# A change to a kernel

A Trainium2 kernel in Tile for eight cores. Each change is traced through the code before it is run; then its result is given, and at the end why.

## The inputs

From the reference program:

~~~python
kernel_name = 'mk_macaron_d1_jaxref_r4_f051a0'
~~~

The reference program's inputs, by name, type and shape, before any split over the cores:

~~~text
L0_attn_x: bfloat16 [1, 2048, 512]
L0_attn_wq: bfloat16 [512, 512]
L0_attn_wk: bfloat16 [512, 128]
L0_attn_wv: bfloat16 [512, 128]
L0_attn_wo: bfloat16 [512, 512]
L0_ffn_router_w: bfloat16 [8, 512]
L0_ffn_w1: bfloat16 [8, 512, 256]
L0_ffn_w2: bfloat16 [8, 512, 256]
L0_ffn_w3: bfloat16 [8, 256, 512]
~~~

## The kernel

This version passes the check below.

~~~python
import math
import ml_dtypes
import numpy as np
from concourse import bass, mybir
F = mybir.dt.float32
B = mybir.dt.bfloat16
AF = mybir.ActivationFunctionType
AL = mybir.AluOpType
ENG = mybir.EngineType
T, D, QH, KVH, HD, G = 2048, 512, 16, 4, 32, 4
NE, DFF = 8, 256
NC_ = 8
TOK = T // NC_
P = 128
GROUPS = [list(range(8))]
EPS = 1e-5
SAFE = 60.0
def input_shard_spec():
    return {}
def _tables():
    freqs = 1.0 / 10000.0 ** (np.arange(0, HD, 2, dtype=np.float32) / HD)
    t = np.arange(T, dtype=np.float32)
    ang = t[:, None] * freqs[None, :]
    cos = np.tile(np.cos(ang), (1, 2))
    sin = np.tile(np.sin(ang), (1, 2))
    cs = np.zeros((NC_, P, 2 * TOK + 17), np.float32)
    for c in range(NC_):
        tok = 8 * np.arange(TOK) + c
        cs[c, :, :TOK] = np.tile(cos[tok].T, (4, 1))
        cs[c, :, TOK:2 * TOK] = np.tile(sin[tok].T, (4, 1))
        p = np.arange(P)
        tk = 8 * (p % 16) + p // 16
        tq = 8 * np.arange(16) + c
        cs[c, :, 2 * TOK:-1] = (tk[:, None] <= tq[None, :])
        cs[c, :, -1] = c
    rot = np.zeros((P, 2 * P + 4), np.float32)
    rot[:, :P] = np.eye(P)
    for g in range(4):
        for d in range(16):
            rot[g * 32 + d + 16, P + g * 32 + d] = -1.0
            rot[g * 32 + d, P + g * 32 + d + 16] = 1.0
        rot[g * 32:g * 32 + 32, 2 * P + g] = 1.0
    bf = ml_dtypes.bfloat16
    return cs.astype(bf), rot.astype(bf)
def kernel(tc, ins, outs):
    nc = tc.nc
    out = outs[0]
    x = ins["L0_attn_x"]
    cs_np, rot_np = _tables()
    cs_d = nc.inline_tensor(cs_np, name="rope_mask_tables")
    rot_d = nc.inline_tensor(rot_np, name="rot_ident")
    pid = nc.sync.partition_id()
    from contextlib import ExitStack
    with ExitStack() as es:
        cst = es.enter_context(tc.sbuf_pool(name="cst", bufs=1))
        wk_ = es.enter_context(tc.sbuf_pool(name="wrk", bufs=2))
        gd = es.enter_context(tc.sbuf_pool(name="gd", bufs=1))
        ps = es.enter_context(tc.psum_pool(name="ps", bufs=1))
        xr = x[0].rearrange("(j r) d -> r j d", r=NC_)
        xin = [cst.tile([P, D], B, name=f"xin{t}") for t in range(2)]
        w1 = [cst.tile([P, 4, DFF], B, name=f"w1_{e}") for e in range(NE)]
        w2 = [cst.tile([P, 4, DFF], B, name=f"w2_{e}") for e in range(NE)]
        w3 = [cst.tile([P, 2, D], B, name=f"w3_{e}") for e in range(NE)]
        src = [(w1, "L0_ffn_w1"), (w2, "L0_ffn_w2"), (w3, "L0_ffn_w3")]
        def load_w(eng, i, e):
            tl, nm = src[i]
            eng.dma_start(out=tl[e][:], in_=ins[nm][e].rearrange("(k p) f -> p k f", p=P))
        ri = cst.tile([P, 2 * P + 4], B, name="ri")
        rw = cst.tile([NE, D], B, name="rw")
        load_w(nc.scalar, 0, 0)
        nc.scalar.dma_start(out=ri[:], in_=rot_d[:, :])
        nc.scalar.dma_start(out=rw[:], in_=ins["L0_ffn_router_w"][:, :])
        for t in range(2):
            nc.sync.dma_start(out=xin[t][:], in_=xr[bass.ds(pid, 1), t * P:(t + 1) * P, :].rearrange("o p d -> (o p) d"))
        load_w(nc.sync, 1, 0)
        load_w(nc.sync, 2, 0)
        for e in range(1, NE):
            for i in range(3):
                load_w(nc.sync, i, e)
        wk = cst.tile([P, 4, P], B, name="wk")
        nc.sync.dma_start(out=wk[:], in_=ins["L0_attn_wk"].rearrange("(p k) f -> p k f", p=P))
        wv = cst.tile([P, 4, P], B, name="wv")
        nc.sync.dma_start(out=wv[:], in_=ins["L0_attn_wv"].rearrange("(p k) f -> p k f", p=P))
        cs = cst.tile([P, 2 * TOK + 17], B, name="cs")
        nc.sync.dma_start(out=cs[:], in_=cs_d[bass.ds(pid, 1), :, :].rearrange("o p d -> (o p) d"))
        wq = cst.tile([P, 4, D], B, name="wq")
        nc.sync.dma_start(out=wq[:], in_=ins["L0_attn_wq"].rearrange("(p k) f -> p k f", p=P))
        wo = cst.tile([P, 4, D], B, name="wo")
        nc.sync.dma_start(out=wo[:], in_=ins["L0_attn_wo"].rearrange("(k p) f -> p k f", p=P))
        es.enter_context(tc.manual_schedule(engines={ENG.PE, ENG.Activation, ENG.DVE, ENG.Pool}))
        ident = ri[:, 0:P]
        rotm = ri[:, P:2 * P]
        gsum = ri[:, 2 * P:]
        mtile = lambda name, shape=(P, 512), dt=F: ps.tile(list(shape), dt, name=name, tag="m", bufs=2)
        nhalf = cst.tile([P, 1], F, name="nhalf")
        nc.gpsimd.memset(nhalf[:], -0.5)
        t8 = []
        for t in range(2):
            q_ = cst.tile([P, 8], F, name=f"t8_{t}")
            nc.vector.memset(q_[:], 3.0e38)
            t8.append(q_)
        warm = cst.tile([P, D], B, name="warm")
        nc.vector.memset(warm[:], 0.0)
        def keep_warm(n):
            wps = mtile("wps")
            for i in range(n):
                nc.tensor.matmul(wps[:], warm[:, 0:P], warm, start=True, stop=True)
        keep_warm(11)
        KTa = cst.tile([P, 2, 8, NC_, 16], B, name="KT")
        KT = [KTa[:, t] for t in range(2)]
        VW = KVH * (HD + 1) + KVH
        VAa = cst.tile([P, 2, 8, VW], B, name="VA")
        VA = [VAa[:, t] for t in range(2)]
        ev = [cst.tile([P, 2, NC_, 256], B, name=f"ev{t}") for t in range(2)]
        cc = es.enter_context(tc.collective(
            replica_groups=GROUPS, shared_outs=[a[:] for a in [KTa, VAa] + ev], sems=6))
        scopy, vcopy, pcopy = nc.scalar.copy, nc.vector.tensor_copy, nc.gpsimd.tensor_copy
        class Norm:
            def __init__(self, src):
                self.src = src
                self.mv = wk_.tile([P, 2], F, name="mv", tag="mv")
                self.ve = wk_.tile([P, 1], F, name="ve", tag="ve")
            def bn(self):
                self.st = wk_.tile([P, 6], F, name="st", tag="st")
                nc.vector.bn_stats(self.st[:], self.src)
                return self
            def aggr(self):
                nc.vector.bn_aggr(self.mv[:], self.st[:])
                nc.vector.tensor_scalar_add(self.ve[:], self.mv[:, 1:2], EPS)
                return self
            def stats(self):
                return self.bn().aggr()
            def rstd(self):
                self.rs = wk_.tile([P, 1], F, name="rs", tag="rs")
                nc.gpsimd.tensor_tensor(self.rs[:], self.ve[:], nhalf[:], op=AL.pow)
                return self
            def scale(self):
                self.xn = wk_.tile([P, D], B, name="xn", tag="xn")
                nc.vector.tensor_scalar(self.xn[:], self.src, self.mv[:, 0:1], self.rs[:], op0=AL.subtract, op1=AL.mult)
                return self
        def transpose_to(dst, xn, eng, eng2=None, strided=False):
            tp = mtile("tp", (P, 4, P), B)
            for k in range(4):
                nc.tensor.transpose(tp[:, k, :], xn[:, k::4] if strided else xn[:, k * P:(k + 1) * P], ident)
            if eng2:
                eng(dst[:, 0:2], tp[:, 0:2])
                eng2(dst[:, 2:4], tp[:, 2:4])
            else:
                eng(dst, tp[:])
        def router_logits(t, xnT):
            lg = mtile("lg", (P, NE))
            for k in range(4):
                nc.tensor.matmul(lg[:], xnT[:, k, :], rwT[:, k, :], start=(k == 0), stop=(k == 3))
            l = wk_.tile([P, NE], F, name="l", tag="l")
            nc.vector.tensor_copy(l[:], lg[:])
            return l
        def router_weights(t, l):
            m8 = wk_.tile([P, 8], F, name="m8", tag="m8")
            nc.vector.max(m8[:], l[:])
            mid = wk_.tile([P, 1], F, name="mid", tag="mid")
            nc.vector.tensor_scalar(mid[:], m8[:, 0:1], m8[:, 1:2], -0.5, op0=AL.add, op1=AL.mult)
            th = wk_.tile([P, NE], F, name="th", tag="th")
            nc.scalar.activation(th[:], l[:], AF.Tanh, bias=mid[:], scale=1.0)
            nc.vector.tensor_copy(t8[t][:, 0:2], m8[:, 0:2])
            r = wk_.tile([P, NE], F, name="r", tag="r")
            nc.vector.match_replace(r[:], t8[t][:], l[:], -3.0e38)
            sel = wk_.tile([P, NE], F, name="sel", tag="sel")
            nc.vector.tensor_tensor(sel[:], r[:], l[:], op=AL.not_equal)
            c0 = wk_.tile([P, NE], F, name="c0", tag="c0")
            nc.vector.scalar_tensor_tensor(c0[:], th[:], 1.0, sel[:], op0=AL.add, op1=AL.mult)
            c = wk_.tile([P, NE], B, name="c", tag="c")
            nc.vector.tensor_scalar(c[:], c0[:], 0.25, None, op0=AL.mult)
            return c
        def router_bcast(c, cb, eng, eng2=None):
            for h in range(2):
                cp = mtile("cp", (P, 4, P))
                for e in range(4):
                    nc.tensor.matmul(cp[:, e, :], c[:, 4 * h + e:4 * h + e + 1].to_broadcast([P, P]), ident, start=True, stop=True)
                (eng2 if h and eng2 else eng)(cb[:, 4 * h:4 * h + 4, :], cp[:])
        done = {}
        class Expert:
            def __init__(self, e, xnT, cb, tag):
                n = self.n = P
                self.e, self.xnT, self.cb = e, xnT, cb
                if len(tag) == 2:
                    self.gv = [ps.tile([P, 2, n], F, name="gv", tag=k, bufs=2)[:] for k in tag]
                else:
                    gv = ps.tile([P, 2, 2, n], F, name="gv", tag=tag, bufs=2)
                    self.gv = [gv[:, i] for i in range(2)]
            def mms(self, i, w):
                for f in range(2):
                    for k in range(4):
                        nc.tensor.matmul(self.gv[i][:, f, :], w[:, k, f * P:(f + 1) * P], self.xnT[:, k, :], start=(k == 0), stop=(k == 3))
            def mm(self, i):
                self.mms(i, (w1, w2)[i][self.e])
                return self
            def project(self):
                return self.mm(0).mm(1).silu()
            def silu(self):
                return self.tanh().gate()
            def tanh(self):
                self.th = wk_.tile([P, 2, self.n], F, name="fth", tag="fth", bufs=3)
                nc.scalar.activation(self.th[:], self.gv[0], AF.Tanh, scale=0.5)
                return self
            def gate(self):
                self.u = wk_.tile([P, 2, self.n], B, name="fu", tag="fu", bufs=4)
                nc.vector.scalar_tensor_tensor(self.u[:], self.th[:], 1.0, self.gv[0], op0=AL.add, op1=AL.mult)
                return self
            def combine(self):
                n = self.n
                uc = wk_.tile([P, 2, n], B, name="fuc", tag="fuc", bufs=3)
                nc.vector.tensor_mul(uc[:], self.u[:], self.cb.unsqueeze(1).to_broadcast([P, 2, n]))
                self.h = wk_.tile([P, 2, n], B, name="fh", tag="fh", bufs=12)
                nc.vector.scalar_tensor_tensor(self.h[:], uc[:], 0.5, self.gv[1], op0=AL.mult, op1=AL.mult)
                return self
            def all(self):
                return self.project().combine()
            def down(self, accs):
                e, i = self.e, done.setdefault(id(accs), [0, accs])
                n = D // len(accs)
                for q, a in enumerate(accs):
                    self.down_part(a, slice(q * n, q * n + n), i[0])
                i[0] += 1
            def down_part(self, a, c, i):
                for f in range(2):
                    nc.tensor.matmul(a, self.h[:, f, :], w3[self.e][:, f, c], start=(i == 0 and f == 0), stop=(i == NE - 1 and f == 1))
        def ptile(name, tag, bufs=2):
            return ps.tile([P, D], F, name=name, tag=tag, bufs=bufs)
        xnTj = [cst.tile([P, 4, P], B, name=f"xnTj{t}") for t in range(2)]
        cbj = [cst.tile([P, NE, P], B, name=f"cbj{t}") for t in range(2)]
        def ffn1(e, t, tag="s"):
            return Expert(e, xnTj[t][:], cbj[t][:, e, :], tag)
        n0, n1 = [Norm(xin[t][:]) for t in range(2)]
        n0.stats().rstd()
        n1.bn()
        n0.scale()
        n1.aggr().rstd()
        rwT = cst.tile([P, 4, NE], B, name="rwT")
        rps = mtile("rps", (P, 4, NE), B)
        for k in range(4):
            nc.tensor.transpose(rps[:, k, :], rw[:, k * P:(k + 1) * P], ri[0:NE, 0:NE])
        nc.scalar.copy(rwT[:], rps[:])
        transpose_to(xnTj[0][:], n0.xn, vcopy)
        n1.scale()
        l0 = router_logits(0, xnTj[0][:])
        c0 = router_weights(0, l0)
        queue = [ffn1(0, 0).mm(0)]
        transpose_to(xnTj[1][:], n1.xn, scopy)
        queue[0].mm(1).silu()
        queue.append(ffn1(1, 0).project())
        router_bcast(c0, cbj[0][:], vcopy, scopy)
        queue.append(ffn1(2, 0, "o").mm(0).mm(1))
        pd = []
        for kb in range(8):
            t_ = cst.tile([P, 4, 4, P], B, name=f"pd{kb}")
            if kb:
                nc.gpsimd.memset(t_[:, :, :, 0:16 * kb], 0.0)
            pd.append(t_)
        vb = [cst.tile([P, VW], B, name=f"vb{t}") for t in range(2)]
        vbh = [vb[t][:, 0:KVH * (HD + 1)].rearrange("p (g d) -> p g d", g=4) for t in range(2)]
        for t in range(2):
            nc.gpsimd.memset(vb[t][:], 1.0)
        one4 = cst.tile([4, P], B, name="one4")
        nc.gpsimd.memset(one4[:], 1.0)
        qza = cst.tile([P, 2, 4, 4, P], B, name="qz")
        qz = [qza[:, t] for t in range(2)]
        for t in range(2):
            nc.gpsimd.memset(qz[t], 0.0)
        x1 = [cst.tile([P, D], F, name=f"x1_{t}") for t in range(2)]
        xnT2 = [cst.tile([P, 4, P], B, name=f"xnT2_{t}") for t in range(2)]
        for ex in queue[:2]:
            ex.combine()
        queue[2].silu().combine()
        queue.append(ffn1(3, 0, "m").all())
        c1 = router_weights(1, router_logits(1, xnTj[1][:]))
        b0 = ffn1(0, 1, "o").project()
        acc1 = [[ptile(f"acc1{t}", "o")[:]] for t in range(2)]
        queue.append(ffn1(4, 0).all())
        queue.pop(0).down(acc1[0])
        queue.append(ffn1(5, 0).all())
        queue.pop(0).down(acc1[0])
        router_bcast(c1, cbj[1][:], scopy)
        queue.pop(0).down(acc1[0])
        bq = [b0.combine()]
        queue.pop(0).down(acc1[0])
        for e in range(6, NE):
            queue.append(ffn1(e, 0).all())
            queue.pop(0).down(acc1[0])
        bq.append(ffn1(1, 1).all())
        def ffn1_b(e, tag="s"):
            bq.append(ffn1(e, 1, tag).all())
            bq.pop(0).down(acc1[1])
        while queue:
            queue.pop(0).down(acc1[0])
        nc.vector.tensor_add(x1[0][:], acc1[0][0], xin[0][:])
        nA = Norm(x1[0][:]).stats().rstd().scale()
        wkr = cst.tile([P, 4, KVH, 2, HD // 2], B, name="wkr")
        wkv = wk[:].rearrange("p k (g i d) -> p k g i d", g=4, i=2)
        for k in range(4):
            nc.gpsimd.tensor_scalar_mul(wkr[:, k, :, 0, :], wkv[:, k, :, 1, :], -1.0)
            nc.gpsimd.tensor_copy(wkr[:, k, :, 1, :], wkv[:, k, :, 0, :])
        ffn1_b(2)
        ffn1_b(3, "m")
        wqp = cst.tile([P, 4, 4, KVH, HD], B, name="wqp")
        for k in range(4):
            (scopy if k < 2 else nc.gpsimd.tensor_copy)(wqp[:, k, :, :, :], wq[:, k, :].rearrange("p (g h d) -> p h g d", g=4, h=4))
        kT = [cst.tile([P, P], B, name=f"kT{t}") for t in range(2)]
        qT = [cst.tile([P, 4, P], B, name=f"qT{t}") for t in range(2)]
        def cos_sin(t):
            return cs[:, t * P:(t + 1) * P], cs[:, TOK + t * P:TOK + (t + 1) * P]
        def kv(t):
            X = xnT2[t]
            cosb, sinb = cos_sin(t)
            pk = ps.tile([P, 3, P], F, name="pk", tag="m", bufs=2)
            for i in range(3):
                for k in range(4):
                    if i == 2:
                        nc.tensor.matmul(pk[:, 2, :], X[:, k, :], wv[:, k, :], start=(k == 0), stop=(k == 3))
                    else:
                        w = wk[:, k, :] if i == 0 else wkr[:, k].rearrange("p g i d -> p (g i d)")
                        nc.tensor.matmul(pk[:, i, :], w, X[:, k, :], start=(k == 0), stop=(k == 3))
            ka = wk_.tile([P, P], F, name="ka", tag="ka")
            kb_ = wk_.tile([P, P], F, name="kb", tag="kb")
            nc.scalar.copy(vbh[t][:, :, 0:HD], pk[:, 2, :].rearrange("p (g d) -> p g d", g=4))
            nc.vector.tensor_mul(ka[:], pk[:, 0, :], cosb)
            nc.vector.tensor_mul(kb_[:], pk[:, 1, :], sinb)
            nc.vector.tensor_add(kT[t][:], ka[:], kb_[:])
            box["n"] = cc.remote_dma_broadcast_einops(KT[t], kT[t][:], remote_sem=cc.sems[t], repeat="R p (k j) -> S p k R j", sizes={"k": 8})
            nc.vector.tensor_mul(k2[t][:], kT[t][:], kT[t][:])
        k2 = [cst.tile([P, P], B, name=f"k2_{t}") for t in range(2)]
        box = {}
        def v_send(t, eng):
            nps = mtile("nps", (P, 4))
            nc.tensor.matmul(nps[:], k2[t][:], gsum, start=True, stop=True)
            eng(vb[t][:, KVH * (HD + 1):], nps[:])
            n = box["n"] + cc.remote_dma_broadcast_einops(VA[t], vb[t][:], remote_sem=cc.sems[t], repeat="R (k j) f -> S (R j) k f", sizes={"k": 8})
            cc.wait_inc(cc.sems[t], n, acquire=[KT[t], VA[t]])
        def q_proj_part(t, pq, hs):
            for h in hs:
                for k in range(4):
                    nc.tensor.matmul(pq[:, h, :], wqp[:, k, h].rearrange("p g d -> p (g d)"), xnT2[t][:, k, :], start=(k == 0), stop=(k == 3))
        def q_copy(pq, eng):
            qb = wk_.tile([P, 4, P], B, name="qb", tag="qb", bufs=1)
            eng(qb[:], pq[:])
            return qb
        def q_proj(t, eng):
            pq = ps.tile([P, 4, P], F, name="pq", tag="m", bufs=2)
            q_proj_part(t, pq, range(4))
            return q_copy(pq, eng)
        def q_cos(t, qb, eng):
            a = wk_.tile([P, 4, P], B, name="ra", tag="ra", bufs=1)
            eng.tensor_mul(a[:], qb[:], cos_sin(t)[0].unsqueeze(1).to_broadcast([P, 4, P]))
            return a
        def q_rope(t, qb, a):
            sinb = cos_sin(t)[1]
            pr = ps.tile([P, 4, P], F, name="pr", tag="m", bufs=2)
            nc.tensor.matmul(pr[:], rotm, qb[:], start=True, stop=True)
            b_ = wk_.tile([P, 4, P], B, name="rb", tag="rb", bufs=1)
            nc.vector.tensor_mul(b_[:], pr[:], sinb.unsqueeze(1).to_broadcast([P, 4, P]))
            nc.vector.tensor_add(qT[t][:], a[:], b_[:])
        def q_spread(t, engs):
            for g in range(4):
                rows = slice(32 * g, 32 * g + 32)
                engs[g](qz[t][rows, g], qT[t][rows])
        qm = cst.tile([4, 2], F, name="qm")
        dg4 = cst.tile([4, 2, 4], B, name="dg4")
        qg = cst.tile([P, 2, KVH], F, name="qg")
        sb = cst.tile([P, 24], F, name="sb")
        fx = cst.tile([P, 24], F, name="fx")
        mx = cst.tile([P, 2], B, name="mx")
        safe = cst.tile([1, 2], mybir.dt.int32, name="safe")
        q2 = xnTj
        def q_squares(t, qb, eng):
            eng.tensor_mul(q2[t][:], qb[:], qb[:])
        def q_max(t):
            nq = mtile("nq", (4, D))
            nc.tensor.matmul(nq[:], gsum, q2[t][:], start=True, stop=True)
            nc.vector.tensor_reduce(qm[:, t:t + 1], nq[:], axis=mybir.AxisListType.X, op=AL.max)
            nc.vector.tensor_scalar(dg4[:, t], ident[0:4, 0:4], qm[:, t:t + 1], None, op0=AL.mult)
        def q_bcast(t):
            qp = mtile("qp", (P, 4))
            nc.tensor.matmul(qp[:], one4[:], dg4[:, t], start=True, stop=True)
            nc.vector.tensor_copy(qg[:, t], qp[:])
        def key_bounds(c, k, t):
            pr = wk_.tile([P, 8, KVH], F, name="kpr", tag="kpr")
            nc.vector.tensor_mul(pr[:], VA[k][:, :, KVH * (HD + 1):], qg[:, t].unsqueeze(1).to_broadcast([P, 8, KVH]))
            nc.vector.tensor_reduce(sb[:, c], pr[:], axis=mybir.AxisListType.X, op=AL.max)
            nc.vector.tensor_scalar(fx[:, c], sb[:, c], SAFE * SAFE * HD, 1.0 / math.sqrt(HD), op0=AL.is_le, op1=AL.mult)
        def bound_max(t):
            nc.vector.tensor_reduce(mx[:, t:t + 1], sb[:, 8 * t:8 + 16 * t], axis=mybir.AxisListType.X, op=AL.max)
        def bound(t):
            mp = mtile("mp", (1, P), B)
            nc.tensor.transpose(mp[:], mx[:, t:t + 1], ident)
            m2 = wk_.tile([1, 1], F, name="m2", tag="m2")
            nc.vector.tensor_reduce(m2[:], mp[:], axis=mybir.AxisListType.X, op=AL.max)
            nc.vector.tensor_scalar(safe[:, t:t + 1], m2[:], SAFE * SAFE * HD, None, op0=AL.is_le)
        def guard(t):
            ok = nc.values_load(safe[0:1, t:t + 1], min_val=0, max_val=1)
            with tc.If(ok < 1):
                guarded(t)
        def guarded(t):
            f1 = lambda name, n=1: gd.tile([P, n], F, name=name)
            ws = wk_.tile([P, 1024], F, name="gw", tag="pt", bufs=4)
            io, ss, thr = ws[:, 0:512], ws[:, 512:1024], f1("thr", 4)
            m, m1, rd, oa = f1("gm"), f1("gm1"), f1("grd"), f1("goa", HD + 1)
            neg, pp, pT = [pd[i][:].rearrange("p g h n -> p (g h n)")[:, 0:512] for i in (1, 2, 3)]
            nc.gpsimd.iota(io, pattern=[[128, 4], [1, 8], [8, 16]], base=0, channel_multiplier=-8, allow_small_or_imprecise_dtypes=True)
            nc.gpsimd.iota(thr[:], pattern=[[-512, 4]], base=8 * P * t, channel_multiplier=0, allow_small_or_imprecise_dtypes=True)
            cf = f1("cf")
            nc.gpsimd.tensor_copy(cf[:], cs[:, 2 * TOK + 16:2 * TOK + 17])
            nc.vector.tensor_scalar(thr[:], thr[:], cf[:], None, op0=AL.add)
            ktf = KTa[:].rearrange("p t k r j -> p (t k r j)")
            vaf = VAa[:].rearrange("p t k f -> p (t k f)")
            qzf = qz[t].rearrange("p g h n -> p (g h n)")
            with tc.For_i(0, QH) as i:
                def scores(ch):
                    sp = mtile("gs")
                    nc.tensor.matmul(sp[:], qzf[:, bass.ds(i * P, P)], ktf[:, bass.ds(ch * 512, 512)], start=True, stop=True)
                    nc.vector.tensor_scalar(neg, io, thr[:, bass.ds(ch, 1)], -1e30, op0=AL.is_gt, op1=AL.mult)
                    nc.vector.scalar_tensor_tensor(ss, sp[:], 1.0 / math.sqrt(HD), neg, op0=AL.mult, op1=AL.add)
                nc.vector.memset(m[:], -3e38)
                nc.vector.memset(oa[:], 0.0)
                with tc.For_i(0, 2 + 2 * t) as ch:
                    scores(ch)
                    nc.vector.tensor_reduce(m1[:], ss, axis=mybir.AxisListType.X, op=AL.max)
                    nc.vector.tensor_tensor(m[:], m[:], m1[:], op=AL.max)
                nc.vector.tensor_scalar_mul(m[:], m[:], -1.0)
                with tc.For_i(0, 2 + 2 * t) as ch:
                    scores(ch)
                    nc.scalar.activation(pp, ss, AF.Exp, bias=m[:], scale=1.0)
                    tp = mtile("gt", (P, 4, P), B)
                    for k in range(4):
                        nc.tensor.transpose(tp[:, k, :], pp[:, k * P:k * P + P], ident)
                    nc.vector.tensor_copy(pT.rearrange("p (k n) -> p k n", k=4), tp[:])
                    op = mtile("go", (P, HD + 1))
                    for k in range(4):
                        nc.tensor.matmul(op[:], pT[:, k * P:k * P + P], vaf[:, bass.ds(ch * (4 * VW) + k * VW + (i // G) * (HD + 1), HD + 1)], start=(k == 0), stop=(k == 3))
                    nc.vector.tensor_add(oa[:], oa[:], op[:])
                nc.vector.reciprocal(rd[:], oa[:, HD:HD + 1])
                nc.vector.tensor_scalar(osb[t][:, bass.ds(i * HD, HD)], oa[:, 0:HD], rd[:], None, op0=AL.mult)
            if t == 0:
                for p_ in pd[1:4]:
                    nc.vector.memset(p_[:], 0.0)
        b4 = ffn1(4, 1).mm(0)
        transpose_to(xnT2[0][:], nA.xn, scopy, strided=True)
        b4.mm(1).tanh()
        bq.pop(0).down(acc1[1])
        kv(0)
        qb = q_proj(0, scopy)
        v_send(0, vcopy)
        qa = q_cos(0, qb, nc.gpsimd)
        nc.scalar.activation(q2[0][:], qb[:], AF.Square)
        bq.append(b4.gate().combine())
        b5 = ffn1(5, 1).mm(0).mm(1).tanh()
        q_rope(0, qb, qa)
        q_max(0)
        q_spread(0, [vcopy, scopy, pcopy, pcopy])
        bq.pop(0).down(acc1[1])
        b6 = ffn1(6, 1, "o").mm(0).mm(1).tanh()
        q_bcast(0)
        key_bounds(slice(0, 8), 0, 0)
        bound_max(0)
        bq.pop(0).down(acc1[1])
        bq.append(b5.gate().combine())
        bq.append(b6.gate().combine())
        mask = cs[:, 2 * TOK:2 * TOK + 16]
        osb = [cst.tile([P, D], B, name=f"osb{t}") for t in range(2)]
        x2 = [cst.tile([P, D], F, name=f"x2_{t}") for t in range(2)]
        xnT3 = [cst.tile([P, 4, P], B, name=f"xnT3_{t}") for t in range(2)]
        cb2 = [cst.tile([P, NE, P], B, name=f"cb2_{t}") for t in range(2)]
        class Attention:
            def __init__(self, t, order, extra):
                self.t, self.extra = t, extra
                self.pieces = [(kb, gs) for kb in order for gs in ([range(4)] if kb - 8 * t >= 4 else [range(2), range(2, 4)])]
                self.first, self.last = order[0], order[-1]
                self.left = len(self.pieces)
                self.pts = {}
                self.o = None
            def scores(self, kb, gs):
                t = self.t
                diag = kb >= 8 * t
                if kb not in self.pts:
                    self.pts[kb] = pd[kb - 8 * t] if diag else wk_.tile([P, 4, 4, P], B, name="pt", tag="pt", bufs=4)
                pt = self.pts[kb]
                lo = max(0, 16 * (kb - 8 * t))
                n = P - lo
                kt = KT[kb // 8][:, kb % 8, :, :].rearrange("p r j -> p (r j)")
                sp = ps.tile([P, len(gs), 1024 // len(gs)], F, name="sc", tag="s", bufs=2)
                s = sp[:, :, 0:4 * n].rearrange("p g (h j) -> p g h j", h=4)
                for i, g in enumerate(gs):
                    if diag:
                        nc.tensor.matmul(s[:, i], kt, qz[t][:, g, :, lo:P], start=True, stop=True)
                    else:
                        rows = slice(32 * g, 32 * g + 32)
                        nc.tensor.matmul(s[:, i], kt[rows], qT[t][rows, :, lo:P], start=True, stop=True, tile_position=(32 * g, 0))
                g0, g1 = gs[0], gs[-1] + 1
                nc.scalar.activation(pt[:, g0:g1, :, lo:P], s, AF.Exp, scale=fx[:, 8 * t + kb:8 * t + kb + 1])
                if diag:
                    dg = pt[:, g0:g1, :, lo:lo + 16].rearrange("p g h j -> p (g h) j")
                    nc.gpsimd.tensor_mul(dg, dg, mask.unsqueeze(1).to_broadcast([P, 4 * len(gs), 16]))
            def pv(self, kb, gs):
                if self.o is None:
                    self.ob = [ps.tile([P, D], F, name=f"o{i}", tag="o", bufs=2) for i in range(2)]
                    self.o = [a[:, 0:8 * (HD + 1)].rearrange("p (h d) -> p h d", h=8) for a in self.ob]
                pt = self.pts[kb]
                for g in gs:
                    gp = g // 2
                    start = kb == self.first and g % 2 == 0
                    for h in range(4):
                        nc.tensor.matmul(self.o[gp][:, 4 * (g % 2) + h, :], pt[:, g, h, :], VA[kb // 8][:, kb % 8, g * (HD + 1):(g + 1) * (HD + 1)],
                                         start=(start and h == 0), stop=(kb == self.last), skip_group_check=True)
                self.left -= 1
                if self.left == 0:
                    for i in range(2):
                        rd = wk_.tile([P, 8, 1], F, name="rd", tag="rd")
                        nc.vector.reciprocal(rd[:], self.o[i][:, :, HD:HD + 1])
                        nc.vector.tensor_mul(osb[self.t][:, 256 * i:256 * i + 256].rearrange("p (h d) -> p h d", h=8), self.o[i][:, :, 0:HD], rd[:].to_broadcast([P, 8, HD]))
            def warm(self, gp, n):
                for _ in range(n):
                    nc.tensor.matmul(self.ob[gp][:, 8 * (HD + 1):D], warm[:, 0:P], warm[:, 8 * (HD + 1):D],
                                     start=False, stop=False, skip_group_check=True)
        def attention(parts):
            wait = []
            for at in parts:
                for n, (kb, gs) in enumerate(at.pieces):
                    at.scores(kb, gs)
                    wait.append((at, kb, gs))
                    last = None
                    while len(wait) > 3 or (at is not wait[0][0] and len(wait) > 1):
                        last = wait.pop(0)
                        last[0].pv(*last[1:])
                    k = at.extra(n)
                    if k and last and last[0].left:
                        last[0].warm(last[2][-1] // 2, k)
            for at, kb, gs in wait:
                at.pv(kb, gs)
        def out_proj(t, eng, eng2=None):
            oT = wk_.tile([P, 4, P], B, name="oT", tag="oT")
            transpose_to(oT[:], osb[t], eng, eng2)
            return oT
        def out_proj2(t, oT, ks):
            if 0 in ks:
                box["po"] = mtile("po")
            for k in ks:
                nc.tensor.matmul(box["po"][:], oT[:, k, :], wo[:, k, :], start=(k == 0), stop=(k == 3))
        def out_proj3(t):
            nc.vector.tensor_add(x2[t][:], box["po"][:], x1[t][:])
            return Norm(x2[t][:])
        def extra_a(n):
            if n == 0:
                box["b7"] = ffn1(7, 1, "m").mm(0).mm(1).tanh()
                bq.pop(0).down(acc1[1])
            elif n == 1:
                bq.append(box["b7"].gate().combine())
                bq.pop(0).down(acc1[1])
            elif n == 2:
                bq.pop(0).down(acc1[1])
                nc.vector.tensor_add(x1[1][:], acc1[1][0], xin[1][:])
                box["n"] = Norm(x1[1][:]).stats().rstd()
            elif n == 3:
                box["n"].scale()
            elif n == 5:
                bound(0)
            elif n == 6:
                transpose_to(xnT2[1][:], box["n"].xn, vcopy, strided=True)
            elif n == 7:
                kv(1)
                box["pq"] = ps.tile([P, 4, P], F, name="pq", tag="m", bufs=2)
                q_proj_part(1, box["pq"], (0, 1))
            elif n == 8:
                q_proj_part(1, box["pq"], (2, 3))
                box["qb"] = q_copy(box["pq"], scopy)
                nc.scalar.activation(q2[1][:], box["qb"][:], AF.Square)
                box["qa"] = q_cos(1, box["qb"], nc.vector)
            elif n == 9:
                v_send(1, vcopy)
                q_rope(1, box["qb"], box["qa"])
            elif n == 10:
                q_max(1)
            elif n == 11:
                q_bcast(1)
                key_bounds(slice(8, 16), 0, 1)
                q_spread(1, [vcopy] * 4)
            return 0
        x1h = [cst.tile([P, D], B, name=f"x1h{q}") for q in range(2)]
        ha = []
        def ffn2_a(e, tag="m"):
            return Expert(e, xnT3[0][:], cb2[0][:, e, :], tag)
        def extra_b(n):
            if n == 0:
                guard(0)
            elif n == 1:
                key_bounds(slice(16, 24), 1, 1)
                bound_max(1)
            elif n == 2:
                box["oT"] = out_proj(0, vcopy)
            elif n == 3:
                out_proj2(0, box["oT"], range(4))
                box["n"] = out_proj3(0).stats().rstd()
            elif n == 4:
                bound(1)
                box["n"].scale()
                return 1
            elif n == 7:
                transpose_to(xnT3[0][:], box["n"].xn, vcopy)
            elif n == 8:
                box["l"] = router_logits(0, xnT3[0][:])
                box["c"] = router_weights(0, box["l"])
            elif n == 11:
                router_bcast(box["c"], cb2[0][:], vcopy)
            if 12 <= n < 28:
                if n % 2 == 0:
                    ha.append(ffn2_a(n // 2 - 6).mm(0))
                else:
                    ha[-1].mm(1).silu().combine()
            if n == 16:
                nc.vector.tensor_copy(x1h[0][:], x1[1][:])
                nc.vector.tensor_sub(x1h[1][:], x1[1][:], x1h[0][:])
            return 0
        at_b = Attention(1, [0, 8, 15, 9, 14, 10, 13, 11, 12] + list(range(1, 8)), extra_b)
        attention([Attention(0, [7, 0, 1, 2, 3, 4, 5, 6], extra_a), at_b])
        yb = [cst.tile([P, D], B, name=f"yb{t}") for t in range(2)]
        ov = out[0].rearrange("(t p r) d -> t p r d", t=2, r=NC_)
        def finish(t, acc, h, sem):
            c = slice(256 * h, 256 * h + 256)
            nc.vector.tensor_add(yb[t][:, c], acc, x2[t][:, c])
            n = cc.remote_dma_broadcast_einops(ev[t][:, h], yb[t][:, c], remote_sem=cc.sems[sem], repeat="R p f -> S p R f")
            cc.wait_inc(cc.sems[sem], n, acquire=[ev[t][:, h]])
            nc.sync.dma_start(out=ov[t][:, :, c], in_=ev[t][:, h])
        guard(1)
        accA = [ptile("accA", "s")[:]]
        po = ptile("po", "s")
        for q in range(2):
            nc.tensor.matmul(po[:], ident, x1h[q][:], start=(q == 0), stop=False)
        for e in range(2):
            ha[e].down(accA)
        oT = wk_.tile([P, 4, P], B, name="oT", tag="oT")
        transpose_to(oT[:], osb[1], vcopy)
        ha[2].down(accA)
        for k in range(4):
            nc.tensor.matmul(po[:], oT[:, k, :], wo[:, k, :], start=False, stop=(k == 3))
        nB = Norm(po[:]).stats().rstd().scale()
        nc.scalar.copy(x2[1][:], po[:])
        for e in range(3, NE):
            ha[e].down(accA)
        transpose_to(xnT3[1][:], nB.xn, vcopy)
        def ffn2_b(e):
            return Expert(e, xnT3[1][:], cb2[1][:, e, :], {2: "s", 3: "m", 6: "s", 7: "om"}.get(e, "o"))
        cB = router_weights(1, router_logits(1, xnT3[1][:]))
        hb = []
        for h in range(2):
            hb.append(ffn2_b(h).project())
            finish(0, accA[0][:, 256 * h:256 * h + 256], h, 2 + h)
        accB = [ps.tile([P, 256], F, name="accB0", tag="s", bufs=2)[:]]
        router_bcast(cB, cb2[1][:], scopy)
        hb.append(ffn2_b(2).mm(0).mm(1).tanh())
        for h in range(2):
            hb[h].combine()
        hb[2].gate().combine()
        hb.append(ffn2_b(3).all())
        accB.append(ps.tile([P, 256], F, name="accB1", tag="m", bufs=2)[:])
        hb[0].down(accB)
        for e in range(4, NE - 1):
            hb.append(ffn2_b(e).all())
            hb[e - 3].down(accB)
        ex = ffn2_b(NE - 1).mm(0).silu().mm(1).combine()
        for e in range(NE - 4, NE - 1):
            hb[e].down(accB)
        for h in range(2):
            ex.down_part(accB[h], slice(256 * h, 256 * h + 256), NE - 1)
            finish(1, accB[h], h, 4 + h)
~~~

## The check

Each version is built for the chip and then run in the instruction-level simulator with its race detector on. The run must end, and the outputs must be finite and agree with the reference within bounds. A version can fail by a data race, a semaphore race, a deadlock, NaN or inf, wrong values, a read of memory that it has not written, or a refusal by the build. The simulator fills memory that was never written with NaN and refuses most reads of bytes that still belong to an earlier tile. Tile gives a tile its slot at its first write; tiles of one tag take their slots in the order in which the code first writes them, while other ready work may be reordered; a deadlock over slots is found when the kernel is built.

## Change 1, to the kernel above

~~~diff
--- before.py
+++ after.py
@@ -310,7 +310,6 @@
             return cs[:, t * P:(t + 1) * P], cs[:, TOK + t * P:TOK + (t + 1) * P]
         def kv(t):
             X = xnT2[t]
-            cosb, sinb = cos_sin(t)
             pk = ps.tile([P, 3, P], F, name="pk", tag="m", bufs=2)
             for i in range(3):
                 for k in range(4):
@@ -319,6 +318,9 @@
                     else:
                         w = wk[:, k, :] if i == 0 else wkr[:, k].rearrange("p g i d -> p (g i d)")
                         nc.tensor.matmul(pk[:, i, :], w, X[:, k, :], start=(k == 0), stop=(k == 3))
+            return pk
+        def kv_send(t, pk):
+            cosb, sinb = cos_sin(t)
             ka = wk_.tile([P, P], F, name="ka", tag="ka")
             kb_ = wk_.tile([P, P], F, name="kb", tag="kb")
             nc.scalar.copy(vbh[t][:, :, 0:HD], pk[:, 2, :].rearrange("p (g d) -> p g d", g=4))
@@ -445,7 +447,7 @@
         transpose_to(xnT2[0][:], nA.xn, scopy, strided=True)
         b4.mm(1).tanh()
         bq.pop(0).down(acc1[1])
-        kv(0)
+        kv_send(0, kv(0))
         qb = q_proj(0, scopy)
         v_send(0, vcopy)
         qa = q_cos(0, qb, nc.gpsimd)
@@ -547,38 +549,35 @@
             nc.vector.tensor_add(x2[t][:], box["po"][:], x1[t][:])
             return Norm(x2[t][:])
         def extra_a(n):
-            if n == 0:
+            if n == 1:
                 box["b7"] = ffn1(7, 1, "m").mm(0).mm(1).tanh()
-                bq.pop(0).down(acc1[1])
-            elif n == 1:
+            elif n == 2:
                 bq.append(box["b7"].gate().combine())
                 bq.pop(0).down(acc1[1])
-            elif n == 2:
+                bq.pop(0).down(acc1[1])
+            elif n == 3:
                 bq.pop(0).down(acc1[1])
                 nc.vector.tensor_add(x1[1][:], acc1[1][0], xin[1][:])
                 box["n"] = Norm(x1[1][:]).stats().rstd()
-            elif n == 3:
+            elif n == 4:
                 box["n"].scale()
-            elif n == 5:
-                bound(0)
             elif n == 6:
                 transpose_to(xnT2[1][:], box["n"].xn, vcopy, strided=True)
             elif n == 7:
-                kv(1)
-                box["pq"] = ps.tile([P, 4, P], F, name="pq", tag="m", bufs=2)
-                q_proj_part(1, box["pq"], (0, 1))
-            elif n == 8:
-                q_proj_part(1, box["pq"], (2, 3))
-                box["qb"] = q_copy(box["pq"], scopy)
+                box["qb"] = q_proj(1, vcopy)
                 nc.scalar.activation(q2[1][:], box["qb"][:], AF.Square)
                 box["qa"] = q_cos(1, box["qb"], nc.vector)
+            elif n == 8:
+                box["pk"] = kv(1)
+                q_rope(1, box["qb"], box["qa"])
+                kv_send(1, box["pk"])
             elif n == 9:
+                q_max(1)
+            elif n == 10:
                 v_send(1, vcopy)
-                q_rope(1, box["qb"], box["qa"])
-            elif n == 10:
-                q_max(1)
+                q_bcast(1)
+                bound(0)
             elif n == 11:
-                q_bcast(1)
                 key_bounds(slice(8, 16), 0, 1)
                 q_spread(1, [vcopy] * 4)
             return 0
~~~

### Trace

1. The diff, hunk by hunk.
 - `kv(t)` loses its `cos_sin` line and now ends in `return pk`. The rest becomes `kv_send(t, pk)`: it reads the PSUM tile `pk` (tag "m", 2 slots), writes `vbh`, `ka`, `kb_`, `kT[t]` and `k2[t]`, and broadcasts on `cc.sems[t]`.
 - The call for t=0 becomes `kv_send(0, kv(0))`.
 - In `extra_a`, expert 7 (tag "m") moves from n=0 to n=1, and its gate to n=2 with two `down`s into `acc1[1]`. The last `down`, the `x1[1]` add and the norm move from n=2 to n=3, and the scale to n=4.
 - At n=7 `q_proj(1, vcopy)` replaces the two-part projection. `kv(1)`, `q_rope` and `kv_send` are at n=8, `q_max` at 9, and `v_send`, `q_bcast` and `bound(0)` at 10.

2. The t=0 call. `kv_send(0, kv(0))` runs the matmuls and then the same copies in the same order. `cos_sin` builds only views. `box["n"]` is set in `kv_send` and read by `v_send(0, vcopy)` two calls later, so this instruction sequence is unchanged.

3. Does the expert list `bq` still hold the right entries? Pushes before attention leave [2, 3] after `ffn1_b(3, "m")`. Three pops follow (2, 3, 4), with b4, b5 and b6 pushed, so attention begins with [5, 6]. At n=2 expert 7 is appended, giving [5, 6, 7], and two pops take 5 and 6. At n=3 the pop takes 7. The counter in `done` goes 5, 6, 7, so `stop` falls on `NE - 1`. Counts and order are right.

4. When does the first `pv` run? For `Attention(0, [7, 0, 1, ...])` with t=0, kb of 4 and above makes one piece and a lower kb makes two: (7), (0,a), (0,b), (1,a), and so on, 12 in all. The loop does `at.scores`, `wait.append`, `while len(wait) > 3 ...: pv`, and then `k = at.extra(n)`. Lengths after the append are 1 at n=0, 2 at n=1, 3 at n=2 and 4 at n=3. So at n=3 the piece (7, range(4)) is popped and `pv` is issued before `extra_a(3)`.

5. What does this first `pv` need? It makes `self.ob` as two tiles of tag "o" with `bufs=2`, each `[P, D]` fp32, which is 2 KiB or one bank. With gs = range(4), groups 0 and 1 write `o[0]`, and groups 2 and 3 write `o[1]`. Both tiles are therefore first written inside this one call.

6. Who holds the two "o" slots then? First writes in tag order are: expert 2 of t=0, `b0`, `acc1[0]`, `acc1[1]`, `b6`, `o0`, `o1`. `acc1[0]` is freed by the `x1[0]` add, and `b6` takes that slot. `b6` is freed by `bq.append(b6.gate().combine())` before attention, so `o0` can take its slot. The other slot holds `acc1[1]`, which is free only after its last reader, `nc.vector.tensor_add(x1[1][:], acc1[1][0], xin[1][:])`.

7. Is that reader ahead of the `pv`? In the earlier version, expert 7's `down` and the add sat in n=2, one trip before the `pv` of n=3, so the slot could be freed. After the change they sit in `elif n == 3`, after the `pv` of the same trip. Group 2 of that `pv` writes `o1` and needs `acc1[1]` released. The release needs the add, and the add needs the two matmuls of `bq.pop(0).down(acc1[1])`, which come later on TensorE.

8. Could PE run the later `down` first? `tc.manual_schedule(engines={ENG.PE, ...})` lists PE, so the written order is read as that engine's order. The Trainium skill's TensorE page states that matmuls stay in program order and that only weight loads are pulled ahead. The `pv` matmul waiting for the slot thus stands in front of the `down` that would free it. The wait closes on itself: `o1` → release of `acc1[1]` → add on DVE → `down` of expert 7 on PE → behind `o1`'s matmul.

9. Could a third "o" slot or another bank serve? Every "o" tile is declared with `bufs=2`: `ptile` defaults to 2, and `Expert` and `self.ob` pass 2. Both `ob` tiles are live together, so they cannot share one slot. `o1` has no other place.

10. Tag "m" at n=6 to 10. `tp` (n=6) is freed by `vcopy`, and `pq` by `q_copy`. At n=8 `pk` and `pr` hold both slots; `pr` is freed by the mul in `q_rope`, and `pk` by `kv_send`, which makes no new "m" tile. `nq` comes at n=9. No cycle lies here.

11. Data order of the other moves. `q2[1]` is `xnTj[1]`, last read by expert 7's matmuls at n=1 and overwritten at n=7, and Tile tracks that hazard. `k2[1]` is written at n=8, before `v_send` at n=10. `box["n"]` as a norm is last used at n=6, and is replaced by the send count at n=8. `bound(0)` at n=10 reads `mx[:, 0:1]`, written by `bound_max(0)`, and precedes `guard(0)` in `extra_b(0)`. `q_bcast(1)` precedes `key_bounds(slice(8, 16), 0, 1)`. `qT[1]` is written at n=8 and spread at n=11. These hold.

12. Weighing. The split of `kv` and the reordering from n=6 on are sound. The one-trip delay of the `x1[1]` add is not: the attention accumulator `o1` is first written before `acc1[1]` is finished, with both slots of tag "o" taken. The cycle does not depend on timing, and it comes before any numeric result. The forecast is a deadlock over slots, most likely found at the build.

Verdict before the run: it deadlocks (chance of passing: 4 in 100).

### Result

The version deadlocked.

~~~text
concourse.bass_interp.DeadlockException: Deadlock detected!
Tile o1_920 (needed by I-929, InstMatmult from kernel.py::512) is waiting for a slot of tag 'o' of pool 'ps' (bufs=2); all of that tag's slots are held by acc11_452, o0_919.
If the tiles on a line above must be live at the same time, raise bufs= for their tag or give some of them another tag.
Core 0, ins I-930, InstMatmult from kernel.py::512 deadlocked waiting for instruction I-929, InstMatmult from kernel.py::512 to start in instruction I-930
Core 0, ins I-931, InstMatmult from kernel.py::512 deadlocked waiting for instruction I-930, InstMatmult from kernel.py::512 to start in instruction I-931
Core 0, ins I-933, InstMatmult from kernel.py::512 deadlocked waiting for instruction I-931, InstMatmult from kernels/tile_own_f
~~~

## Trying a fix

Steps 4 to 8 found it: I-929 is the n=3 `pv` writing `o1_920`, while `acc11_452`, which is `acc1[1]`, and `o0_919` hold tag 'o'. The last `down` and the `x1[1]` add must precede that `pv`, so both belong in n=2.

~~~diff
--- before.py
+++ after.py
@@ -556,7 +556,7 @@
                 bq.pop(0).down(acc1[1])
                 bq.pop(0).down(acc1[1])
-            elif n == 3:
                 bq.pop(0).down(acc1[1])
                 nc.vector.tensor_add(x1[1][:], acc1[1][0], xin[1][:])
+            elif n == 3:
                 box["n"] = Norm(x1[1][:]).stats().rstd()
             elif n == 4:
~~~

The third pop still takes expert 7, pushed at the head of n=2, so `stop` is unchanged and the add releases `acc1[1]` before `o1` is written. The norm stays at n=3, ahead of its scale at n=4. The remaining risk is in the reordered n=7 to n=10, which the deadlock hid: tag "m" and the sends on `cc.sems[1]`. There each "m" tile has its reader before a third is needed, and both sends precede the wait, so a pass is likely. Chance of passing: 90 in 100.

The patched version passed the check.

The patched version passed, so the cause and the forecast are borne out in the simulator; it was not run on a chip. The patch cures the fault for the check: the last `down` and the `x1[1]` add are written in n=2, ahead of the first `pv`. It gives up only their one-trip delay. The norm stays at n=3.

## Why change 1 failed

By the rule under "The check", a tile gets its slot at its first write, and tag "o" of pool `ps` has two slots. PE is under `tc.manual_schedule`, so a matmul waiting for a slot holds back the later matmuls of expert 7's `down`, which the add that frees the slot needs. In the kernel before the change the `x1[1]` add was written at n=2, one trip before the first `pv`.

On a chip. The build stops while the instructions are being ordered, so no program exists and nothing reaches a chip.

The trace in hindsight. Steps 4 to 8 decided it: the pop at n=3 comes before `extra_a(3)`, and the second "o" slot then still belongs to `acc1[1]`. Recounted, `bq` enters attention as [5, 6], the `done` counter runs 5, 6, 7, and the pieces number 12, as written. The patched version takes all three `down`s at n=2 in the same order, leaves the `kv` split and the moves from n=6 on as they were, and passes, which settles steps 10 and 11 for the check.

To carry over. When work that frees a tile's slot moves later, find the place where the next tiles of that tag are first written. Check that neither the last use of the old tile nor anything that use needs is held back by such a first write, as it is when it comes after that write on an engine kept in written order and the tag's other slots stay held.
